# A change to a kernel

A Trainium2 kernel in raw Bass. Each change is traced through the code before it is run; then its result is given, and at the end why.

## The reference

~~~python
import numpy as np
import jax
import jax.numpy as jnp
def _softmax(x, axis=-1):
    return jax.nn.softmax(x, axis=axis)
def _gelu(x):
    return jax.nn.gelu(x, approximate=True)
def _silu(x):
    return jax.nn.silu(x)
def _sigmoid(x):
    return jax.nn.sigmoid(x)
def _layernorm(x, axis=-1, eps=1e-05):
    m = jnp.mean(x, axis=axis, keepdims=True)
    v = jnp.var(x, axis=axis, keepdims=True)
    return (x - m) / jnp.sqrt(v + eps)
def _scatter_add(tgt, idx, src, axis=0):
    return tgt.at[idx].add(src)
def _segment_sum(src, seg, n):
    return jax.ops.segment_sum(src, seg, n)
kernel_name = 'mk_cond_resid_d1_seqx_r4_7cbe75'
def setup_inputs(seed: int=0):
    np.random.seed(seed)
    _w = jnp.asarray
    def _rec_inputs():
        import jax
        import jax.numpy as jnp
        _rk = jax.random.key(seed)
        x = 7.22e-05 + 1 * jax.random.normal(jax.random.fold_in(_rk, 1), (32, 256, 256), jnp.float32)
        _lenS = 256 - jax.random.randint(jax.random.fold_in(_rk, 7), (32,), 0, max(1, 256 // 4) + 1, jnp.int32)
        _lenS2 = 256 - jax.random.randint(jax.random.fold_in(_rk, 8), (32,), 0, max(1, 256 // 4) + 1, jnp.int32)
        cond_8 = jax.random.uniform(jax.random.fold_in(_rk, 11), (32, 8), jnp.float32, 0.0, 0.999837)
        return (x, cond_8)
    x, cond_8 = _rec_inputs()
    def _L0_cond_setup():
        import jax, jax.numpy as jnp
        import numpy as np
        key = jax.random.key(seed)
        k1, k2, k3, k4, k5 = jax.random.split(key, 5)
        B, N, T, O, G = (32, 64, 256, 256, 8)
        x = jax.random.normal(k1, (B, N, T), dtype=jnp.float32)
        y = jax.random.uniform(k2, (B, G), dtype=jnp.float32)
        weight = jax.random.normal(k3, (G, O, T), dtype=jnp.float32) * (1.0 / np.sqrt(T))
        mask = jax.random.uniform(k4, (O, T), dtype=jnp.float32)
        bias = jax.random.normal(k5, (O,), dtype=jnp.float32)
        return {'x': x, 'y': y, 'weight': weight, 'mask': mask, 'bias': bias}
    _L0_cond_all = _L0_cond_setup()
    _L0_cond_in = {k: v for k, v in _L0_cond_all.items() if k in ('weight', 'mask', 'bias')}
    del _L0_cond_all
    return {'x': x, 'cond_8': cond_8, 'L0_cond_weight': _L0_cond_in['weight'], 'L0_cond_mask': _L0_cond_in['mask'], 'L0_cond_bias': _L0_cond_in['bias']}
def reference(x, cond_8, L0_cond_weight, L0_cond_mask, L0_cond_bias):
    import jax
    import jax.numpy as jnp
    def _L0_cond_ref(x, y, weight, mask, bias):
        import jax, jax.numpy as jnp
        import numpy as np
        masked_w = weight * mask[None, :, :]
        w_bot = jnp.einsum('bg,got->bot', y, masked_w)
        return jnp.einsum('bnt,bot->bno', x, w_bot) + bias
    x = x + _L0_cond_ref(x, cond_8, L0_cond_weight, L0_cond_mask, L0_cond_bias)
    return x
_drawn_inputs = setup_inputs
def setup_inputs(seed=0):
    import zlib
    import numpy as np
    out = dict(_drawn_inputs(seed))
    spreads = {}
    factors = {}
    for name, (base, spread) in spreads.items():
        noise = np.random.default_rng([zlib.crc32(name.encode()), seed]).standard_normal(out[name].shape)
        drawn = base * np.exp(spread * noise) if base else spread * noise
        out[name] = jnp.asarray(drawn.astype(out[name].dtype))
    for name, factor in factors.items():
        out[name] = (out[name] * factor).astype(out[name].dtype)
    return out
~~~

## The kernel

This version passes the check below. Lines that stand in the diff are not repeated here, as marked.

~~~python
from contextlib import ExitStack
import concourse.bass as bass
from concourse import mybir
P = 128
F32 = mybir.dt.float32
F32R = mybir.dt.float32r
BF16 = mybir.dt.bfloat16
# ... lines 8 to 43 stand in the diff
        def psum(name, shape):
# ... lines 45 to 132 stand in the diff
        def _(pool):
            nc.gpsimd.memset(ident[:], 0.0).then_inc(ident_zeroed, 1)
            pool.wait_ge(ident_zeroed, 1)
            nc.gpsimd.affine_select(out=ident[:], in_=ident[:], compare_op=ALU.not_equal, fill=1.0, base=0,
                                    pattern=[[-1, P]], channel_multiplier=1).then_inc(ident_ready, 1)
            nc.gpsimd.memset(one_at[:], 0.0).then_inc(one_zeroed, 1)
# ... lines 139 to 176 stand in the diff
                diagonal = k == c * KC // CHUNKS
# ... lines 178 to 368 stand in the diff
~~~

## The check

Each version is built for the chip and then run in the instruction-level simulator with its race detector on. The run must end, and the outputs must be finite and agree with the reference within bounds. A version can fail by a data race, a semaphore race, a deadlock, NaN or inf, wrong values, a read of memory that it has not written, or a refusal by the build. The simulator fills memory that was never written with NaN and refuses most reads of bytes that still belong to an earlier tile.

## Change 1, to the kernel above

~~~diff
--- before.py
+++ after.py
@@ -8,36 +8,35 @@
 ALU = mybir.AluOpType
 ACT = mybir.ActivationFunctionType
 AX_X = mybir.AxisListType.X
-AX_XY = mybir.AxisListType.XY
+B, N, T, O, G = 32, 256, 256, 256, 8
 BANK = 512
 TILES = 4
 ROWS = P // TILES
+RT = ROWS // G
+R = TILES * RT
+QU = 4
+KC = T // P
+HO = O // P
+SPAN = R * QU
+CHUNKS = O // SPAN
+UNITS = CHUNKS * KC
+PAIRS = B // 2
+PAIR = 2 * N * KC
+HALF = PAIR // 2
+BY_SPREAD = 2
 XS = 8
 OS = 4
 TS = 4
 WS = 4
-QU = 4
-WARM = 2
-def conditional_residual(nc, x, cond, weight, mask, bias, out):
-    B, N, T = x.shape
-    G, O, _ = weight.shape
-    R = P // G
-    RT = R // TILES
-    KC = T // P
-    J = N // P
-    PAIRS = B // 2
-    CHUNKS = O // (R * QU)
-    UNITS = CHUNKS * KC
-    PAIR = 2 * J * T
-    RUNS = UNITS * TILES * QU
-    SPAN = O // CHUNKS
-    assert O == N == T and QU * B * R == 2 * PAIR == 4 * BANK and J * O == BANK
-    assert QU * T == PAIR and CHUNKS == OS == TILES == 4 and RUNS * 2 * RT == PAIR == 2 * KC * O
-    assert KC == 2 and SPAN * 2 == P and QU * RT * 2 == ROWS and QU * B * RT == BANK
-    x_dram = x.rearrange("(i b) (p j) t -> i p b (j t)", b=2, j=J)
-    out_dram = out.rearrange("(i b) (p j) o -> i p b (j o)", b=2, j=J)
-    weight_dram = weight.rearrange("g (c r q) t -> c r g (q t)", r=R, q=QU)
-    mask_dram = mask.rearrange("(c r q) t -> c r (q t)", r=R, q=QU)
+SLOTS = 4
+WARM = 8
+AT_SPREAD = T
+AT_Y = AT_SPREAD + BY_SPREAD * P
+AT_BIAS = AT_Y + B * RT
+FRONT = AT_BIAS + HO
+def conditional_residual(nc, x, front, weight, mask, out):
+    assert QU * T == PAIR and O == N == T and QU * B * RT == BANK and R * BY_SPREAD == ROWS
+    assert SPAN * 2 == P and QU * RT * 2 == ROWS and KC == HO == BY_SPREAD == 2 and TILES == QU
     with ExitStack() as ctx:
         def sb(name, shape, dt=F32):
             return ctx.enter_context(nc.sbuf_tensor(name, shape, dt))
@@ -45,88 +44,85 @@
             return ctx.enter_context(nc.psum_tensor(name, shape, F32))
         def sem(name):
             return ctx.enter_context(nc.semaphore(name))
-        w_raw = sb("w_raw", [P, RUNS, B, RT])
+        w_raw = sb("w_raw", [P, KC * O, B])
         w_hi = sb("w_hi", [P, WS, 2, KC * O], F32R)
         w_lo = sb("w_lo", [P, WS, 2, KC * O], F32R)
         weights = sb("weights", [P, CHUNKS, PAIR])
-        y = sb("y", [P, B, RT])
+        first = sb("first", [P, FRONT])
         x_ring = sb("x_ring", [P, XS, PAIR])
+        x_hi = sb("x_hi", [P, TS, PAIR], F32R)
+        x_lo = sb("x_lo", [P, TS, PAIR], F32R)
         out_ring = sb("out_ring", [P, OS, PAIR])
-        xt_hi = sb("xt_hi", [P, TS, KC, 2, J, P], F32R)
-        xt_lo = sb("xt_lo", [P, TS, KC, 2, J, P], F32R)
-        bias_rows = sb("bias_rows", [P, O])
-        bias_wide = sb("bias_wide", [P, 2 * J, O])
+        zeros = sb("zeros", [P, P])
         ident = sb("ident", [P, P])
         one_at = sb("one_at", [P, SPAN + P], BF16)
-        one_of = sb("one_of", [P, QU, B, RT], BF16)
+        one_of = sb("one_of", [P, QU * RT, B], BF16)
         firsts = sb("firsts", [P, ROWS])
-        cond_rows = sb("cond_rows", [B, G])
-        cond_wide = sb("cond_wide", [B, R, G])
-        diag = sb("diag", [P, RT])
-        slots = psum("slots", [P, 4, PAIR])
-        def transposes(i):
-            return slots[:, 2 * (i % 2) + 1, :]
-        def products(i):
-            return slots[:, 2 * (i % 2), :]
-        yt_psum = slots[:, 3, 0:B]
-        cond_loaded = sem("cond_loaded")
-        bias_loaded = sem("bias_loaded")
-        bias_widened = sem("bias_widened")
+        slots = psum("slots", [P, SLOTS, PAIR])
+        masks = slots[:, 2:4, :].rearrange("p s f -> p (s f)").rearrange("p (q c t) -> p q c t", q=QU, c=BY_SPREAD)
+        y = first[:, AT_Y:AT_Y + B * RT]
+        def bias(h):
+            return first[:, AT_BIAS + h:AT_BIAS + h + 1]
+        front_loaded = sem("front_loaded")
+        zeroed = sem("zeroed")
         ident_zeroed = sem("ident_zeroed")
         ident_ready = sem("ident_ready")
         firsts_ready = sem("firsts_ready")
         one_zeroed = sem("one_zeroed")
         one_ready = sem("one_ready")
-        cond_widened = sem("cond_widened")
-        yt_ready = sem("yt_ready")
-        diag_ready = sem("diag_ready")
-        y_ready = sem("y_ready")
         first_loaded = [sem(f"first_loaded{h}") for h in range(2)]
         chunk_loaded = [sem(f"chunk_loaded{c}") for c in range(1, CHUNKS)]
+        mask_spread = sem("mask_spread")
         masked_by_dve = sem("masked_by_dve")
         masked_by_pool = sem("masked_by_pool")
         unit_ready = sem("unit_ready")
         raw_by_act = sem("raw_by_act")
         raw_by_dve = sem("raw_by_dve")
-        w_hi_ready = sem("w_hi_ready")
-        w_lo_first = sem("w_lo_first")
-        w_lo_ready = sem("w_lo_ready")
         x_loaded = [sem(f"x_loaded{s}") for s in range(XS)]
         stored = [sem(f"stored{s}") for s in range(OS)]
-        transposed = sem("transposed")
-        xt_hi_ready = sem("xt_hi_ready")
-        xt_lo_ready = sem("xt_lo_ready")
+        x_hi_first = sem("x_hi_first")
+        x_lo_first = sem("x_lo_first")
+        x_hi_ready = sem("x_hi_ready")
+        x_lo_ready = sem("x_lo_ready")
+        w_hi_ready = sem("w_hi_ready")
+        w_lo_ready = sem("w_lo_ready")
         products_ready = sem("products_ready")
-        half_ready = sem("half_ready")
-        half_done = sem("half_done")
-        evacuated = sem("evacuated")
+        evacuated = [sem(f"evacuated{h}") for h in range(HO)]
         block = ctx.enter_context(nc.Block())
-        HALF = PAIR // 2
         def raw_slot(u, s):
-            flat = w_raw[:].rearrange("p m b r -> p (m b r)")
-            return flat[:, (2 * u + s) * PAIR:(2 * u + s + 1) * PAIR]
-        def parts(i):
-            high, low = (w[:, i % WS].rearrange("p b (m r) -> p m b r", r=RT) for w in (w_hi, w_lo))
-            return w_raw[:, :, 2 * i:2 * i + 2, :], high, low
+            at = 2 * ((u % KC) * CHUNKS + u // KC) + s
+            return w_raw[:].rearrange("p m b -> p (m b)")[:, at * PAIR:(at + 1) * PAIR]
+        def raw_pair(i):
+            return w_raw[:, :, 2 * i:2 * i + 2].rearrange("p m b -> p b m")
         @block.sync
         def _(sp):
             def load_pair(i):
-                sp.dma_start(x_ring[:, i % XS, :].rearrange("p (b f) -> p b f", b=2),
-                             x_dram[i]).then_inc(x_loaded[i % XS], 16)
-            sp.dma_start(cond_rows[:], cond).then_inc(cond_loaded, 16)
-            for h in range(2):
-                cols = slice(h * HALF, (h + 1) * HALF)
-                sp.dma_start(weights[:, 0, cols], weight_dram[0, :, :, cols]).then_inc(first_loaded[h], 16)
+                sp.dma_start(x_ring[:, i % XS, :], x[i]).then_inc(x_loaded[i % XS], 16)
+            def store_half(i, h):
+                sp.wait_ge(evacuated[h], i + 1)
+                sp.dma_start(out[i, :, h * HALF:(h + 1) * HALF], out_ring[:, i % OS, h * HALF:(h + 1) * HALF]
+                             ).then_inc(stored[i % OS], 16)
+            sp.dma_start(first[:], front).then_inc(front_loaded, 16)
             for c in range(1, CHUNKS):
-                sp.dma_start(weights[:, c, :], weight_dram[c]).then_inc(chunk_loaded[c - 1], 16)
-            load_pair(0)
-            load_pair(1)
-            sp.dma_start(bias_rows[:], bias.rearrange("(a o) -> a o", a=1).broadcast_to([P, O])).then_inc(bias_loaded, 16)
-            for i in range(2, XS):
+                sp.dma_start(weights[:, c, :], weight[c]).then_inc(chunk_loaded[c - 1], 16)
+                if c >= BY_SPREAD:
+                    sp.dma_start(out_ring[:, c, :], mask[c - BY_SPREAD]).then_inc(chunk_loaded[c - 1], 16)
+            for i in range(XS):
                 load_pair(i)
-            for i in range(XS, PAIRS):
-                sp.wait_ge(transposed, i - XS + 1)
-                load_pair(i)
+            for i in range(PAIRS - 1):
+                if i + XS < PAIRS:
+                    if i == 0:
+                        sp.wait_ge(products_ready, HO)
+                    elif i == 1:
+                        sp.wait_ge(x_lo_first, 1)
+                    else:
+                        sp.wait_ge(x_lo_ready, i - 1)
+                    load_pair(i + XS)
+                sp.wait_ge(evacuated[0], i + 1)
+                sp.wait_ge(evacuated[1], i + 1)
+                sp.dma_start(out[i], out_ring[:, i % OS, :]).then_inc(stored[i % OS], 16)
+            store_half(PAIRS - 1, 0)
+            store_half(PAIRS - 1, 1)
             for s in range(OS):
                 sp.wait_ge(stored[s], 16 * (PAIRS // OS + (s == OS - 1)))
         @block.gpsimd
@@ -139,38 +135,33 @@
             pool.wait_ge(ident_ready, 1)
             pool.wait_ge(one_zeroed, 1)
             nc.gpsimd.tensor_copy(
-                one_at[:, SPAN:2 * SPAN].rearrange("p (i r q) -> p i r q", i=TILES, q=QU),
-                ident[:].rearrange("p (i f) -> p i f", i=TILES)[:, :, 0:QU * RT].rearrange("p i (q r) -> p i r q", r=RT),
+                one_at[:, SPAN:2 * SPAN].rearrange("p (i f) -> p i f", i=TILES),
+                ident[:].rearrange("p (i f) -> p i f", i=TILES)[:, :, 0:QU * RT],
             ).then_inc(one_ready, 1)
             pool.wait_ge(firsts_ready, 1)
             nc.gpsimd.tensor_copy(
-                one_of[:], firsts[:, 0:QU * RT].rearrange("p (q r) -> p q r", r=RT).unsqueeze(2).broadcast_to([P, QU, B, RT]),
+                one_of[:], firsts[:, 0:QU * RT].unsqueeze(2).broadcast_to([P, QU * RT, B]),
             ).then_inc(one_ready, 1)
-            pool.wait_ge(chunk_loaded[1], 32)
-            nc.gpsimd.tensor_tensor(weights[:, 2, :], weights[:, 2, :], out_ring[:, 2, :],
-                                    ALU.mult).then_inc(masked_by_pool, 1)
-            pool.wait_ge(bias_loaded, 16)
-            nc.gpsimd.tensor_copy(bias_wide[:], bias_rows[:].unsqueeze(1).broadcast_to([P, 2 * J, O])
-                                  ).then_inc(bias_widened, 1)
-            for i in range(1, PAIRS):
-                pool.wait_ge(w_hi_ready, i + 1)
-                raw, high, low = parts(i)
-                nc.gpsimd.tensor_tensor(low, raw, high.bitcast(F32), ALU.subtract).then_inc(w_lo_ready, 1)
+            for c in range(BY_SPREAD, CHUNKS):
+                pool.wait_ge(chunk_loaded[c - 1], 32)
+                nc.gpsimd.tensor_tensor(weights[:, c, :], weights[:, c, :], out_ring[:, c, :],
+                                        ALU.mult).then_inc(masked_by_pool, 1)
+            pool.wait_ge(x_loaded[1], 16)
+            nc.gpsimd.tensor_copy(x_hi[:, 1, :], x_ring[:, 1, :]).then_inc(x_hi_first, 1)
+            pool.wait_ge(x_hi_first, 1)
+            nc.gpsimd.tensor_tensor(x_lo[:, 1, :], x_ring[:, 1, :], x_hi[:, 1, :].bitcast(F32),
+                                    ALU.subtract).then_inc(x_lo_first, 1)
         @block.tensor
         def _(pe):
-            def transpose_pair(i):
-                if i < 2:
-                    pe.wait_ge(raw_by_dve, UNITS - 1 + i)
-                else:
-                    pe.wait_ge(xt_lo_ready, i - 1)
-                pe.wait_ge(x_loaded[i % XS], 16 * (i // XS + 1))
-                src = x_ring[:, i % XS, :].rearrange("p (b j t) -> p b j t", b=2, j=J)
-                dst = transposes(i).rearrange("p (k b j n) -> p k b j n", k=KC, b=2, j=J)
-                for k in range(KC):
-                    for b in range(2):
-                        for j in range(J):
-                            last = nc.tensor.transpose(dst[:, k, b, j, :], src[:, b, j, k * P:(k + 1) * P], ident[:])
-                last.then_inc(transposed, 1)
+            def spread_masks():
+                pe.wait_ge(front_loaded, 16)
+                for c in range(BY_SPREAD):
+                    for i in range(TILES):
+                        rows = slice(i * ROWS, (i + 1) * ROWS)
+                        last = nc.tensor.matmul(masks[:, i, c, :],
+                                                first[rows, AT_SPREAD + c * P:AT_SPREAD + (c + 1) * P],
+                                                first[rows, 0:T], start=True, stop=True)
+                    last.then_inc(mask_spread, 1)
             def weigh_unit(u):
                 c, k = u // KC, u % KC
                 whole = slots[:, 2 * (u % 2):2 * (u % 2) + 2, :].rearrange("p s f -> p (s f)")
@@ -178,191 +169,176 @@
                 if u >= 2:
                     pe.wait_ge(raw_by_act, u - 1)
                     pe.wait_ge(raw_by_dve, u - 1)
-                if k == 0:
-                    if c == 0:
-                        pe.wait_ge(masked_by_dve, 2)
-                    elif c == 1:
-                        pe.wait_ge(masked_by_dve, 3)
-                    elif c == 2:
-                        pe.wait_ge(masked_by_pool, 1)
-                    else:
-                        pe.wait_ge(masked_by_dve, 4)
+                if u == 1 or u == 2:
+                    pe.wait_ge(masked_by_dve, 3)
+                if c >= BY_SPREAD and k == 0:
+                    pe.wait_ge(masked_by_pool, c - BY_SPREAD + 1)
+                for q in range(QU):
+                    if u == 0 and q % 2 == 0:
+                        pe.wait_ge(masked_by_dve, q // 2 + 1)
+                    for i in range(TILES):
+                        rows = slice(i * ROWS, (i + 1) * ROWS)
+                        at = (i * QU + q) * B * RT
+                        last = nc.tensor.matmul(whole[:, at:at + B * RT],
+                                                weights[rows, c, q * T + k * P:q * T + (k + 1) * P],
+                                                y[rows], start=True, stop=not diagonal)
+                        if not diagonal and q == QU - 1 and i % 2 == 1:
+                            last.then_inc(unit_ready, 1)
                 if diagonal:
                     if u == 0:
                         pe.wait_ge(one_ready, 2)
                     at = SPAN * (1 - c % 2)
                     for i in range(TILES):
                         rows = slice(i * ROWS, (i + 1) * ROWS)
-                        nc.tensor.matmul(whole[:, i * BANK:(i + 1) * BANK], one_at[rows, at:at + P],
-                                         one_of[rows].rearrange("p q b r -> p (q b r)"), start=True, stop=False)
-                for q in range(QU):
-                    for i in range(TILES):
-                        rows = slice(i * ROWS, (i + 1) * ROWS)
-                        at = (i * QU + q) * B * RT
-                        last = nc.tensor.matmul(whole[:, at:at + B * RT],
-                                                weights[rows, c, q * T + k * P:q * T + (k + 1) * P],
-                                                y[rows].rearrange("p b r -> p (b r)"), start=not diagonal,
-                                                stop=not diagonal or q == QU - 1)
-                        if q == QU - 1 and i % 2 == 1:
+                        last = nc.tensor.matmul(whole[:, i * BANK:(i + 1) * BANK], one_at[rows, at:at + P],
+                                                one_of[rows].rearrange("p m b -> p (m b)"), start=False, stop=True)
+                        if i % 2 == 1:
                             last.then_inc(unit_ready, 1)
             def multiply_pair(i):
-                pe.wait_ge(xt_lo_ready, i + 1)
-                if i == 0:
-                    pe.wait_ge(w_lo_first, 1)
+                if i >= SLOTS:
+                    pe.wait_ge(evacuated[0], i - SLOTS + 1)
+                    pe.wait_ge(evacuated[1], i - SLOTS + 1)
+                if i == 1:
+                    pe.wait_ge(x_lo_first, 1)
                 else:
-                    pe.wait_ge(w_lo_ready, i)
-                if i >= 2:
-                    pe.wait_ge(evacuated, i - 1)
-                for b in range(2):
-                    for j in range(J):
-                        dst = products(i)[:, (b * J + j) * O:(b * J + j + 1) * O]
+                    pe.wait_ge(x_lo_ready, i - 1)
+                pe.wait_ge(w_lo_ready, i)
+                for h in range(HO):
+                    for b in range(2):
+                        dst = slots[:, i % SLOTS, h * HALF + b * N:h * HALF + (b + 1) * N]
                         for k in range(KC):
-                            high, low = xt_hi[:, i % TS, k, b, j, :], xt_lo[:, i % TS, k, b, j, :]
-                            wh, wl = (w[:, i % WS, b].rearrange("p (c k f) -> p k c f", k=KC, f=SPAN)[:, k]
-                                      for w in (w_hi, w_lo))
-                            nc.tensor.matmul(dst, high, wh, start=(k == 0), stop=False)
-                            nc.tensor.matmul(dst, high, wl, start=False, stop=False)
-                            last = nc.tensor.matmul(dst, low, wh, start=False, stop=(k == KC - 1))
-                    if b == 0 and i == PAIRS - 1:
-                        last.then_inc(half_ready, 1)
-                last.then_inc(products_ready, 1)
-            pe.wait_ge(ident_ready, 1)
-            pe.wait_ge(cond_widened, 1)
-            nc.tensor.transpose(yt_psum, cond_wide[:].rearrange("b r g -> b (r g)"),
-                                ident[0:B, 0:B]).then_inc(yt_ready, 1)
+                            wh, wl = (w[:, i % WS, b, k * O + h * P:k * O + (h + 1) * P] for w in (w_hi, w_lo))
+                            xh, xl = (v[:, i % TS, (k * 2 + b) * N:(k * 2 + b + 1) * N] for v in (x_hi, x_lo))
+                            nc.tensor.matmul(dst, wh, xh, start=(k == 0), stop=False)
+                            nc.tensor.matmul(dst, wh, xl, start=False, stop=False)
+                            last = nc.tensor.matmul(dst, wl, xh, start=False, stop=(k == KC - 1))
+                    last.then_inc(products_ready, 1)
+            pe.wait_ge(zeroed, 1)
             for _ in range(WARM):
-                nc.tensor.matmul(slots[:, 0, 0:P], ident[:], ident[:], start=True, stop=True)
-            pe.wait_ge(y_ready, 1)
+                nc.tensor.matmul(slots[:, 0, 0:P], zeros[:], zeros[:], start=True, stop=True)
+            spread_masks()
             for u in range(UNITS):
                 weigh_unit(u)
-            transpose_pair(0)
-            transpose_pair(1)
-            multiply_pair(0)
-            transpose_pair(2)
-            transpose_pair(3)
+            pe.wait_ge(raw_by_act, UNITS)
+            pe.wait_ge(raw_by_dve, UNITS)
+            pe.wait_ge(x_loaded[0], 16)
+            for h in range(HO):
+                for b in range(2):
+                    for k in range(KC):
+                        last = nc.tensor.matmul(slots[:, 0, h * HALF + b * N:h * HALF + (b + 1) * N],
+                                                w_raw[:, k * O + h * P:k * O + (h + 1) * P, b],
+                                                x_ring[:, 0, (k * 2 + b) * N:(k * 2 + b + 1) * N],
+                                                start=(k == 0), stop=(k == KC - 1))
+                last.then_inc(products_ready, 1)
             for i in range(1, PAIRS):
                 multiply_pair(i)
-                if i + 3 < PAIRS:
-                    transpose_pair(i + 3)
         @block.scalar
         def _(act):
             for h in range(2):
                 cols = slice(h * HALF, (h + 1) * HALF)
-                act.dma_start(out_ring[:, 0, cols], mask_dram[0, :, cols].unsqueeze(1).broadcast_to([R, G, HALF])
-                              ).then_inc(first_loaded[h], 16)
-            for c in range(1, CHUNKS):
-                act.dma_start(out_ring[:, c, :], mask_dram[c].unsqueeze(1).broadcast_to([R, G, PAIR])
-                              ).then_inc(chunk_loaded[c - 1], 16)
-            def high_pair(i):
-                act.wait_ge(transposed, i + 1)
+                act.dma_start(weights[:, 0, cols], weight[0, :, cols]).then_inc(first_loaded[h], 16)
+            def high_x(i):
+                act.wait_ge(x_loaded[i % XS], 16 * (i // XS + 1))
                 if i >= TS:
-                    act.wait_ge(products_ready, i - TS + 1)
-                nc.scalar.copy(xt_hi[:, i % TS].rearrange("p k b j n -> p (k b j n)"),
-                               transposes(i)).then_inc(xt_hi_ready, 1)
+                    act.wait_ge(products_ready, HO * (i - TS + 1))
+                nc.scalar.copy(x_hi[:, i % TS, :], x_ring[:, i % XS, :]).then_inc(x_hi_ready, 1)
             def high_weights(i):
-                if i == 0:
+                if i == 1:
                     act.wait_ge(raw_by_act, UNITS)
                     act.wait_ge(raw_by_dve, UNITS)
                 if i >= WS:
-                    act.wait_ge(products_ready, i - WS + 1)
-                raw, high, _ = parts(i)
-                nc.scalar.copy(high, raw).then_inc(w_hi_ready, 1)
-            def store_pair(i):
-                act.wait_ge(evacuated, i + 1)
-                act.dma_start(out_dram[i], out_ring[:, i % OS, :].rearrange("p (b f) -> p b f", b=2)
-                              ).then_inc(stored[i % OS], 16)
+                    act.wait_ge(products_ready, HO * (i - WS + 1))
+                nc.scalar.copy(w_hi[:, i % WS], raw_pair(i)).then_inc(w_hi_ready, 1)
+            def finish(i):
+                act.wait_ge(products_ready, HO * i + 1)
+                if i >= OS:
+                    act.wait_ge(stored[i % OS], 16 * (i // OS))
+                nc.scalar.activation(out_ring[:, i % OS, 0:HALF], slots[:, i % SLOTS, 0:HALF], ACT.Identity,
+                                     bias=bias(0)).then_inc(evacuated[0], 1)
             for u in range(UNITS):
                 act.wait_ge(unit_ready, 2 * u + 1)
                 nc.scalar.copy(raw_slot(u, 0), slots[:, 2 * (u % 2), :]).then_inc(raw_by_act, 1)
-            high_pair(0)
-            high_weights(0)
-            high_pair(1)
             high_weights(1)
+            high_x(2)
             high_weights(2)
-            for i in range(PAIRS - 1):
-                if i == 0:
-                    high_pair(2)
+            act.wait_ge(front_loaded, 16)
+            for i in range(PAIRS):
+                finish(i)
                 if i + 3 < PAIRS:
-                    high_pair(i + 3)
+                    high_x(i + 3)
                     high_weights(i + 3)
-                store_pair(i)
-            for b, (done, count) in enumerate(((half_done, 1), (evacuated, PAIRS))):
-                act.wait_ge(done, count)
-                act.dma_start(out_dram[PAIRS - 1, :, b, :], out_ring[:, OS - 1, b * J * O:(b + 1) * J * O]
-                              ).then_inc(stored[OS - 1], 16)
         @block.vector
         def _(dve):
-            dve.wait_ge(cond_loaded, 16)
-            nc.vector.tensor_copy(cond_wide[:], cond_rows[:].unsqueeze(1).broadcast_to([B, R, G])).then_inc(cond_widened, 1)
+            nc.vector.memset(zeros[:], 0.0).then_inc(zeroed, 1)
             dve.wait_ge(ident_ready, 1)
-            nc.vector.tensor_reduce(diag[:], ident[:].rearrange("p (i r g) -> p r i g", i=TILES, r=RT), axis=AX_XY,
-                                    op=ALU.add).then_inc(diag_ready, 1)
             nc.vector.tensor_reduce(firsts[:], ident[:].rearrange("p (i f) -> p f i", i=TILES), axis=AX_X,
                                     op=ALU.add).then_inc(firsts_ready, 1)
-            dve.wait_ge(diag_ready, 1)
-            dve.wait_ge(yt_ready, 1)
-            nc.vector.tensor_tensor(y[:], yt_psum.unsqueeze(2).broadcast_to([P, B, RT]),
-                                    diag[:].unsqueeze(1).broadcast_to([P, B, RT]), ALU.mult).then_inc(y_ready, 1)
+            dve.wait_ge(mask_spread, 1)
             for h in range(2):
-                dve.wait_ge(first_loaded[h], 32)
-                cols = slice(h * HALF, (h + 1) * HALF)
-                nc.vector.tensor_tensor(weights[:, 0, cols], weights[:, 0, cols], out_ring[:, 0, cols],
-                                        ALU.mult).then_inc(masked_by_dve, 1)
-            def mask_chunk(c):
-                dve.wait_ge(chunk_loaded[c - 1], 32)
-                nc.vector.tensor_tensor(weights[:, c, :], weights[:, c, :], out_ring[:, c, :],
-                                        ALU.mult).then_inc(masked_by_dve, 1)
-            def low_pair(i):
-                dve.wait_ge(xt_hi_ready, i + 1)
-                high, low = (xt[:, i % TS].rearrange("p k b j n -> p (k b j n)") for xt in (xt_hi, xt_lo))
-                nc.vector.tensor_tensor(low, transposes(i), high.bitcast(F32),
-                                        ALU.subtract).then_inc(xt_lo_ready, 1)
-            def finish(i, lo, hi, done):
-                cols = slice(lo * J * O, hi * J * O)
+                dve.wait_ge(first_loaded[h], 16)
+                cols = weights[:, 0, h * HALF:(h + 1) * HALF].rearrange("p (q t) -> p q t", t=T)
+                nc.vector.tensor_tensor(cols, cols, masks[:, 2 * h:2 * h + 2, 0, :], ALU.mult).then_inc(masked_by_dve, 1)
+            dve.wait_ge(mask_spread, 2)
+            dve.wait_ge(chunk_loaded[0], 16)
+            cols = weights[:, 1, :].rearrange("p (q t) -> p q t", t=T)
+            nc.vector.tensor_tensor(cols, cols, masks[:, :, 1, :], ALU.mult).then_inc(masked_by_dve, 1)
+            def low_x(i):
+                dve.wait_ge(x_hi_ready, i - 1)
+                nc.vector.tensor_tensor(x_lo[:, i % TS, :], x_ring[:, i % XS, :], x_hi[:, i % TS, :].bitcast(F32),
+                                        ALU.subtract).then_inc(x_lo_ready, 1)
+            def low_weights(i):
+                dve.wait_ge(w_hi_ready, i)
+                nc.vector.tensor_tensor(w_lo[:, i % WS], raw_pair(i), w_hi[:, i % WS].bitcast(F32),
+                                        ALU.subtract).then_inc(w_lo_ready, 1)
+            def finish(i):
+                dve.wait_ge(products_ready, HO * (i + 1))
                 if i >= OS:
                     dve.wait_ge(stored[i % OS], 16 * (i // OS))
-                result = out_ring[:, i % OS, cols].rearrange("p (a r q) -> p a r q", r=RT, q=QU)
-                offset = bias_wide[:].rearrange("p a o -> p (a o)")[:, cols].rearrange("p (a r q) -> p a r q", r=RT, q=QU)
-                nc.vector.tensor_tensor(result, products(i)[:, cols].rearrange("p (a q r) -> p a r q", r=RT, q=QU),
-                                        offset, ALU.add).then_inc(done, 1)
+                nc.vector.tensor_scalar(out_ring[:, i % OS, HALF:PAIR], slots[:, i % SLOTS, HALF:PAIR], bias(1), None,
+                                        ALU.add).then_inc(evacuated[1], 1)
             for u in range(UNITS):
-                if u == 1:
-                    mask_chunk(1)
-                if u == 4:
-                    mask_chunk(3)
                 dve.wait_ge(unit_ready, 2 * u + 2)
                 nc.vector.tensor_copy(raw_slot(u, 1), slots[:, 2 * (u % 2) + 1, :]).then_inc(raw_by_dve, 1)
-            low_pair(0)
-            dve.wait_ge(w_hi_ready, 1)
-            raw, high, low = parts(0)
-            nc.vector.tensor_tensor(low, raw, high.bitcast(F32), ALU.subtract).then_inc(w_lo_first, 1)
-            low_pair(1)
-            dve.wait_ge(bias_widened, 1)
-            dve.wait_ge(masked_by_pool, 1)
-            for i in range(PAIRS - 1):
-                dve.wait_ge(products_ready, i + 1)
-                finish(i, 0, 2, evacuated)
-                if i == 0:
-                    low_pair(2)
+            low_weights(1)
+            low_x(2)
+            low_weights(2)
+            dve.wait_ge(front_loaded, 16)
+            for i in range(PAIRS):
+                finish(i)
                 if i + 3 < PAIRS:
-                    low_pair(i + 3)
-            dve.wait_ge(half_ready, 1)
-            finish(PAIRS - 1, 0, 1, half_done)
-            dve.wait_ge(products_ready, PAIRS)
-            finish(PAIRS - 1, 1, 2, evacuated)
-_INS = ["x", "cond_8", "L0_cond_weight", "L0_cond_mask", "L0_cond_bias"]
+                    low_x(i + 3)
+                    low_weights(i + 3)
 def kernel(**inputs):
     import numpy as np
     import concourse.bacc as bacc
     from concourse.bass_utils import run_bass_kernel_spmd
+    x, cond, weight, mask, bias = (np.asarray(inputs[name]) for name in (
+        "x", "cond_8", "L0_cond_weight", "L0_cond_mask", "L0_cond_bias"))
+    x_in = x.reshape(PAIRS, 2, N, KC, P).transpose(0, 4, 3, 1, 2).reshape(PAIRS, P, PAIR)
+    weight_in = weight.reshape(G, CHUNKS, TILES, QU, RT, T).transpose(1, 2, 4, 0, 3, 5).reshape(CHUNKS, P, PAIR)
+    rows = mask.reshape(CHUNKS, TILES, QU, RT, T)
+    mask_in = np.broadcast_to(rows[BY_SPREAD:].transpose(0, 1, 3, 2, 4)[:, :, :, None],
+                              (CHUNKS - BY_SPREAD, TILES, RT, G, QU, T)).reshape(CHUNKS - BY_SPREAD, P, PAIR)
+    front = np.zeros((P, FRONT), np.float32)
+    front[:, 0:T] = rows[:BY_SPREAD].transpose(2, 0, 1, 3, 4).reshape(P, T)
+    spread = front[:, AT_SPREAD:AT_Y].reshape(TILES, BY_SPREAD, R, BY_SPREAD, R, G)
+    for c in range(BY_SPREAD):
+        for r in range(R):
+            spread[:, c, r, c, r, :] = 1.0
+    front[:, AT_SPREAD:AT_Y] = spread.reshape(P, BY_SPREAD * P)
+    y = np.zeros((TILES, RT, G, RT, B), np.float32)
+    for r in range(RT):
+        y[:, r, :, r, :] = cond.T
+    front[:, AT_Y:AT_BIAS] = y.reshape(P, B * RT)
+    front[:, AT_BIAS:FRONT] = bias.reshape(HO, P).T
     nc = bacc.Bacc("TRN2", target_bir_lowering=False, num_devices=1)
     arrays, args = {}, []
-    for name in _INS:
-        a = np.ascontiguousarray(inputs[name])
+    for name, a in (("x", x_in), ("front", front), ("weight", weight_in), ("mask", mask_in)):
+        a = np.ascontiguousarray(a)
         arrays[f"in_{name}"] = a
         args.append(nc.dram_tensor(f"in_{name}", a.shape, mybir.dt.from_np(a.dtype), kind="ExternalInput").ap())
-    shape = inputs["x"].shape
-    out = nc.dram_tensor("out", shape, F32, kind="ExternalOutput").ap()
+    out = nc.dram_tensor("out", (PAIRS, P, PAIR), F32, kind="ExternalOutput").ap()
     conditional_residual(nc, *args, out)
     result = run_bass_kernel_spmd(nc, [arrays], core_ids=[0])
-    return result.results[0]["out"]
+    got = np.asarray(result.results[0]["out"]).reshape(PAIRS, P, HO, 2, N)
+    return np.ascontiguousarray(got.transpose(0, 3, 4, 2, 1).reshape(B, N, O))
~~~

### Trace

1. Hunks in order.
   - Constants: shapes become module constants. Weight, mask, bias, cond and x are re-laid on the host, and `first` carries the masks, spread matrix, y and bias.
   - Buffers: `w_raw` becomes `[P, 512, 32]`. `x_hi`, `x_lo` and `zeros` are added. `masks` lies over PSUM slots 2 and 3 (banks 4 to 7).
   - SP: new loads, and stores per pair.
   - Pool: masks chunks 2 and 3, and splits x pair 1.
   - PE: `spread_masks` is added, the transposes are gone, the diagonal matmul moves after the q loop, and pair 0 runs in plain fp32.
   - ACT and DVE: they split x and weights, and each evacuates one half.
   - Host: packing in, unpacking out.

2. Constants. RT=4, R=16, SPAN=64, CHUNKS=4, UNITS=8, PAIRS=16, PAIR=1024, HALF=512, FRONT=256+256+128+2=642. The asserts hold: 4*256=1024, 4*32*4=512, 16*2=32, 64*2=128, 4*4*2=32. SBUF is 64 (`w_raw`) + 32 (w splits) + 16 + 2.5 + 32 + 32 (x splits) + 16 + about 2.5, or about 197 KiB. The Trainium skill's SBUF page leaves about 208 KiB, so it fits. PSUM is 4*1024 fp32, exactly 16 KiB.

3. Host packing of masks. The `front` partition is q*32 + c*16 + tile*4 + rt. The spread block for c has ones from row (c, r) to column r*8+g. The product therefore lands on partition tile*32+rt*8+g, which is the (tile, rt, g) order of `weight_in`. The layout is right.

4. Unit columns. `at = (i * QU + q) * B * RT`, and y columns are r*32+b, so m = i*16+q*4+r, the natural o inside chunk c. `raw_slot` for u=2 (c=1, k=0) starts at 2*1*1024 elements, m=64. The last unit, u=7, starts at 14*1024, m=448. These match `k * O + h * P` in the pair loop.

5. `spread_masks` hazards. Row tile i writes bank 4+i only, so row tiles do not share a bank. Is c=0 read while c=1 is written? `last.then_inc(mask_spread, 1)` fires after c=0, and DVE then waits for 1 and for `first_loaded[h]`. It reads `masks[:, 2 * h:2 * h + 2, 0, :]`, in banks 4 and 5 and then 6 and 7. PE meanwhile runs c=1 into columns 256 to 511 of those banks, with no wait between. The bytes differ, but the bank and quadrants are the same. The Trainium skill's PSUM page calls that a collision. This is a possible fault that depends on timing or on how banks are judged.

6. Unit 1 overwrites the masks in slots 2 and 3. `if u == 1 or u == 2: pe.wait_ge(masked_by_dve, 3)` covers all three DVE readers. Unit 0 writes slots 0 and 1, which only earlier warm-up matmuls on PE used.

7. Diagonal units: u=0 (c=0,k=0), u=2 (c=1,k=0), u=5 and u=7. Does the addition of the identity survive the new order? For u=0, i=0, the matmuls into bank 0 are:
   - q=0, columns 0 to 127, `start=True`
   - q=1, columns 128 to 255, `start=True`
   - q=2, columns 256 to 383, `start=True`
   - q=3, columns 384 to 511, `start=True`
   - then columns 0 to 511 with `one_at`, `start=False, stop=True`

   The Trainium skill's PSUM page says a first matmul clears the written-bits of the whole 2 KiB bank over the quadrants written. M is 128, so all quadrants are cleared. After q=3 only columns 384 to 511 have bits set. The closing matmul adds there and overwrites columns 0 to 383. Those columns then hold only the 0/1 selector pattern, and the y-weighted sum is gone.

8. Does anything restore bits between? PE issues nothing else between the q=3 matmul of row tile i and the `one_at` matmul; the loops only write the other banks. The removed code opened the bank once, `one_at` with `start=True, stop=False`, and let the q matmuls accumulate with `start=not diagonal`. Non-diagonal units accumulate nothing, so repeated starts are harmless there. The same loss repeats at i=1, 2, 3 and at u=2, 5, 7.

9. Size of the loss. In each diagonal block three of four q groups lose their weights for all batches. Half of the (c, k) blocks are diagonal, so 3/8 of the bottleneck matrix becomes identity alone. Outputs are sums over t of x times weights of order 0.1, so the error is of order one and finite.

10. Identity pattern itself. `one_at` columns 64+i*16+f take ident column i*32+f. `one_of[p, m, b]` is 1 when p mod 32 is m. Even c uses at=64 and odd c uses at=0, giving t offset 0 or 64. The pattern is right, and `one_ready` 2 covers both copies.

11. x ring. Pair 8 into slot 0 waits for `products_ready` 2, and pair 9 into slot 1 for `x_lo_first`. Pair 10 waits for `x_lo_ready` 1, which is pair 2's split; pair 15, at i=7, waits for 6, pair 7's split. `high_x(5)` waits for `products_ready` 4, after pair 1 has been multiplied. These close.

12. Weights and PSUM slots. `high_weights(5)` waits for 4. Pair 4 reuses slot 0 after `evacuated[0]` and `evacuated[1]` reach 1. ACT reads bank 2s and DVE bank 2s+1, each after its half is multiplied.

13. Stores. Pool's mask reads of `out_ring` 2 and 3 precede units 4 and 6, hence all products. The last slot totals 16*5=80, matching three whole stores and two halves. No cycle appears: ACT's pair 8 load is issued after PE's pair 0 products, which need only earlier work.

14. Weighing. Step 7 is certain on every schedule and, by the PSUM page, gives wrong numbers on a chip. Step 5 is a possible bank conflict at disjoint bytes; a strict checker would report it first. The forecast is wrong values, with the bank conflict as runner-up.

Verdict before the run: it gives wrong values (chance of passing: 14 in 100).

### Result

The version failed with a data race.

~~~text
PsumBankConflict: PSUM bank conflict (core 0): DVE READ(slots) and the earlier PE WRITE(slots) both use PSUM bank 4, partitions 0-31, and nothing orders them: the earlier instruction is PE instruction #13 and engine DVE is only synchronized with PE instructions through #12.
Prior Instruction I-172 :  PE Matmult out=[dt.float32@slots_set+2304:[[4096, 128], [1, 256]]] in=[dt.float32@first_set:[[642, 32], [1, 256]], dt.float32@first_set+384:[[642, 32], [1, 128]]] start_tensor_calc=True stop_tensor_calc=True tile_size=(32, 128) tile_position=(0, 0) 
Current Instruction I-905 : DVE TensorTensor wait:S[first_loaded0]>=16 out=[dt.float32@weights_set:[[4096, 128], [1, 512]]] in=[dt.float32@weights_set:[[4096, 128], [1, 512]], dt.float32@slots_set+2048:[[4096, 128], [512, 2], [1, 256]]] op=AluOpType.mult  update:S[masked_by_dve]++1
~~~

## Trying a fix

Step 5 found it: I-905 is DVE's h=0 multiply, and PE #13, I-172, opens c=1 in bank 4 beyond the awaited #12. DVE must await both spreads. Step 7's lost sums are mended too: each diagonal bank opens once, at q=0, keeping the closing selector matmul.

~~~diff
--- before.py
+++ after.py
@@ -182,5 +182,5 @@
                         last = nc.tensor.matmul(whole[:, at:at + B * RT],
                                                 weights[rows, c, q * T + k * P:q * T + (k + 1) * P],
-                                                y[rows], start=True, stop=not diagonal)
+                                                y[rows], start=not diagonal or q == 0, stop=not diagonal)
                         if not diagonal and q == QU - 1 and i % 2 == 1:
                             last.then_inc(unit_ready, 1)
@@ -274,5 +274,5 @@
             nc.vector.tensor_reduce(firsts[:], ident[:].rearrange("p (i f) -> p f i", i=TILES), axis=AX_X,
                                     op=ALU.add).then_inc(firsts_ready, 1)
-            dve.wait_ge(mask_spread, 1)
+            dve.wait_ge(mask_spread, 2)
             for h in range(2):
                 dve.wait_ge(first_loaded[h], 16)
~~~

Count 2 orders all eight spreading matmuls before the first DVE read, and PE reaches it without needing DVE's masks, so no cycle arises. In diagonal units q=0 clears the bank's bits, q=1 to 3 overwrite their own columns, and the selector adds everywhere. The main risks are the simulator's treatment of that mixed group and a fault in the many rewritten loops that the early stop hid. Chance of passing: 80 in 100.

The patched version passed the check.

The run confirms that count 2 removes the conflict and that the patched version's outputs are within bounds; it was not run on a chip. Both edits ran together, but the `start` edit touches no wait, so the conflict was removed by the count. The run does not test the `start` edit alone. The patch cures the fault. It gives up the overlap of the c=0 multiplies with the c=1 spread, and leaves the later `dve.wait_ge(mask_spread, 2)`, before the chunk 1 multiply, redundant. One increment after both c values, with DVE waiting for 1, would give the same order. It is not true that DVE must await both spreads: PE could instead wait for `masked_by_dve` 2 before its c=1 matmuls, which orders them after the two c=0 reads.

## Why change 1 failed

The rule for the conflict is on the PSUM page of the Trainium skill: a TensorE write and a VectorE read that overlap in time in one bank and quadrant collide, even at disjoint columns. On a chip, whenever the two overlap, the run completes with an error status and the read can return wrong data. Before the change DVE read the mask from `out_ring`, in SBUF, after its load, so the mask multiply used no PSUM bank.

For the diagonal units the same page says that a `start=True` matmul clears the written-bits of its whole bank over the quadrants written.

The trace in hindsight. Step 5 found the exact pair, but closed with "a possible fault that depends on timing or on how banks are judged". Step 14 then ranked it below the value fault. The check looks for missing order, and `mask_spread` 1 orders nothing at c=1. DVE's read also comes before the matmuls of unit 0, which wait for `masked_by_dve`, so it is met first. Step 14 even wrote that a strict checker would report it first, against its own forecast.

Step 13 is wrong in a detail: "ACT's pair 8 load" is issued by SP through `load_pair(i + XS)`.

The second fault, in steps 7 to 9, follows from the written-bit rule. The failing run stopped before any matmul of unit 0, and the patched version already carries the mend, so no run showed this second fault itself.

To carry over. When a PSUM tile is filled in stages and another engine reads an early stage, check that every later write to the same bank and quadrant, even at disjoint columns, is ordered either before that read or after it. Rank a missing order above a value fault that shows only in the outputs.
